# A change to a kernel

A Trainium2 kernel in raw Bass. Each change is traced through the code before it is run; then its result is given, and at the end why.

## The inputs

From the reference program:

~~~python
kernel_name = 'mk_conv_preact_d2_conv_nchw32_b2f674'
~~~

The reference program's inputs, by name, type and shape:

~~~text
x: float32 [4, 32, 512, 512]
L0_conv_kernel: float32 [5, 5]
L1_conv_pn_g: float32 [32]
L1_conv_pn_b: float32 [32]
L1_conv_k1_ln_g: float32 [16]
L1_conv_k1_ln_b: float32 [16]
L1_conv_k1_ws: float32 [16, 128]
L1_conv_k1_wb: float32 [16, 16]
L1_conv_k1_bb: float32 [16]
L1_conv_k2_ln_g: float32 [16]
L1_conv_k2_ln_b: float32 [16]
L1_conv_k2_ws: float32 [16, 128]
L1_conv_k2_wb: float32 [16, 16]
L1_conv_k2_bb: float32 [16]
L1_conv_k3_ln_g: float32 [32]
L1_conv_k3_ln_b: float32 [32]
L1_conv_k3_ws: float32 [32, 256]
L1_conv_k3_wb: float32 [32, 32]
L1_conv_k3_bb: float32 [32]
L1_conv_k4_ln_g: float32 [32]
L1_conv_k4_ln_b: float32 [32]
L1_conv_k4_ws: float32 [32, 256]
L1_conv_k4_wb: float32 [32, 32]
L1_conv_k4_bb: float32 [32]
~~~

## The kernel

This version passes the check below. Parts that the changes do not touch are left out, as marked.

~~~python
import concourse.bass as bass
from concourse import mybir
from contextlib import ExitStack
import math
import numpy as np
F32 = mybir.dt.float32
I32 = mybir.dt.int32
ALU = mybir.AluOpType
ACT = mybir.ActivationFunctionType
AX = mybir.AxisListType
P = 128
C = 32
CP = C // 2
WS = 8
NB = 8
BR = 28
FREE = WS * WS * C
RSQRT_GUESS = 1597463007.0
LAYERS = ("a", "d", "e", "z")
# ... lines 20 to 34 left out
def conv_kan_kernel(nc, x, cols, rows, ident_in, shift_in, ones_in, mask_in, centre_in, out):
    B, _, H, W = x.shape
# ... lines 37 to 47 left out
def phase1(nc, ctx, x, rows, shift_in, ones_in, mask_in, y0, gn2):
    B, _, H, W = x.shape
    NG = B * CP
    NBI, NS, LAST = conv_blocks(H)
# ... lines 52 to 54 left out
    NX, NY = 4, 2
    assert NG % 4 == 0 and NG >= 8 and NBI > NS
    xg = x.rearrange("b (c s) h w -> (b c) s h w", s=2)
    def sem(name):
        return ctx.enter_context(nc.semaphore(name))
    def lanes(r):
        return 4 if r < ROUNDS - 1 else NS - 4 * (ROUNDS - 1)
    with ExitStack() as c1:
        def sb(name, shape, dt=F32):
            return c1.enter_context(nc.sbuf_tensor(name, shape, dt))
        def pb(name, n=512):
            return c1.enter_context(nc.psum_tensor(name, [P, n], F32))
        X = [sb(f"X{k}", [P, NS, XW]) for k in range(NX)]
        Y = [sb(f"Y{k}", [P, UNITS, W]) for k in range(NY)]
# ... lines 69 to 93 left out
        x_loaded = [sem(f"x_loaded{k}") for k in range(NX)]
        y_stored = [sem(f"y_stored{k}") for k in range(NY)]
# ... lines 96 to 113 left out
        FULL = NBI - 1 - NS
# ... lines 115 to 127 left out
        def _(sp):
# ... lines 129 to 139 left out
            def load(k, n):
                for s in range(2):
                    p0 = 64 * s
                    img = xg[n, s]
                    done = x_loaded[k]
                    sp.dma_start(X[k][p0 + 2:p0 + 32, 0, 2:W + 2], img[0:BR + 2, :]).then_inc(done, 16)
                    src = bass.AP(tensor=img.tensor, offset=img.offset + (BR - 2) * W, ap=[[W, 32], [BR * W, NS - 1], [1, W]])
                    sp.dma_start(X[k][p0:p0 + 32, 1:NS, 2:W + 2], src).then_inc(done, 16)
                    src = bass.AP(tensor=img.tensor, offset=img.offset + (BR * NS - 2) * W, ap=[[W, 32], [BR * W, FULL], [1, W]])
                    sp.dma_start(X[k][p0 + 32:p0 + 64, 0:FULL, 2:W + 2], src).then_inc(done, 16)
                    sp.dma_start(X[k][p0 + 32:p0 + 34 + LAST, FULL, 2:W + 2], img[H - LAST - 2:H, :]).then_inc(done, 16)
            for k in range(NX):
                load(k, k)
            with sp.Fori(1, NG // NX) as m:
                for k in range(NX):
                    sp.wait_ge(conv_done, NX * m + k - (NX - 1))
                    load(k, NX * m + k)
            sp.wait_ge(gn2_ready, 1)
            sp.dma_start(gn2.rearrange("(o b) c k -> o (b c) k", o=1), g2o[0:1, :, :]).then_inc(gn2_stored, 16)
            sp.wait_ge(gn2_stored, 16)
        @block.gpsimd
        def _(pool):
            for k in range(NX):
                nc.gpsimd.memset(X[k][:, :, :], 0.0).then_inc(cleared, 1)
            def store(k, n):
                yn = y0[n // CP, :, n % CP]
                for q, j, r, count, height in stores():
                    row = BR * (NS * (q % 2) + 4 * r + j)
                    src = Y[k][32 * j:32 * j + height, 4 * r + q:4 * (r + count - 1) + q + 1:4, :]
                    base = yn[q // 2, row:row + height, :]
                    dst = bass.AP(tensor=base.tensor, offset=base.offset, ap=[[W, height], [4 * BR * W, count], [1, W]])
                    pool.dma_start(dst, src).then_inc(y_stored[k], 16)
# ... lines 172 to 175 left out
            for k in range(NY):
                pool.wait_ge(y_stored[k], 16 * STORES * (NG // NY))
        @block.scalar
        def _(act):
            A = nc.scalar.activation
            def sum_x(k, n):
                act.wait_ge(x_loaded[k % NX], 16 * LOADS * ((n - k % NX) // NX + 1))
# ... lines 183 to 187 left out
                A(junk[:, 0:NS, :], X[k % NX][:, :, :], ACT.Copy, accum_out=part1[k % 2][:, 0:1]).then_inc(x_summed, 1)
                act.wait_ge(x_summed, n + 1)
                A(junk[:, 0:NS, :], X[k % NX][:, :, :], ACT.Square, accum_out=part1[k % 2][:, 1:2]).then_inc(x_sums, 1)
# ... lines 191 to 219 left out
        def _(dve):
# ... lines 221 to 224 left out
            def settle():
                dve.wait_ge(v1, steps["base"] + steps["n"])
# ... lines 227 to 294 left out
            def sum_y(k, n):
                dve.wait_ge(y_ready, UNITS * (n + 1))
                dve.wait_ge(y_squared, ROUNDS * (n + 1))
                step(nc.vector.tensor_reduce(part2[:, bass.ds(2 * n, 1)], ysum[k % 2][:, :], AX.X, ALU.add))
                nc.vector.tensor_reduce(part2[:, bass.ds(2 * n + 1, 1)], ysq[k % 2][:, :], AX.X, ALU.add).then_inc(y_summed, 1)
            def group(k, n, stored, more):
                if stored is not None:
                    dve.wait_ge(y_stored[k % NY], stored)
# ... lines 303 to 345 left out
        def _(pe):
            def gate(s, value):
                pe.wait_ge(s, value)
                if not isinstance(value, int):
                    pe.sem_inc(pe_gate, 1)
# ... lines 351 to 393 left out
                             stop=True).then_inc(sums2_ready, 1)
GROUP_STEPS = 1 + 4 + 11 + 3
def phase2(nc, ctx, y0, gn2, cols, rows, ident_in, out, B, H, W, NT, TB):
    def sem(name):
        return ctx.enter_context(nc.semaphore("k_" + name))
    def sb(name, n):
        return ctx.enter_context(nc.sbuf_tensor(name, [P, n], F32))
    gtab = nc.dram_tensor("gtab", [B, P, 3], F32).ap()
# ... lines 402 to 407 stand in the diff
    anchor = [sb(f"anchor{k}", FREE) for k in range(3)]
    prod = [sb(f"prod{k}", FREE) for k in range(3)]
    ratio = {"a": sb("ratio0", FREE), "d": sb("ratio1", FREE)}
    ratio["z"], ratio["e"] = ratio["a"], ratio["d"]
    sil = {n: sb("sil" + n, FREE) for n in LAYERS}
    rstd = {n: sb("rstd" + n, 256) for n in "pazde"}
    CW = {}
    at = 0
    for n, size in (("eye", 32), ("we", 288), ("wz", 288), ("ta", 144), ("td", 144), ("gp", 1), ("bp", 1), ("ge", 1), ("be", 1),
# ... lines 417 to 422 left out
    eye = part("eye")
    wa, wd = sb("wa", 288), sb("wd", 288)
    bias_w = sb("bias_w", 32)
# ... lines 426 to 428 left out
    one = sb("one", 512)
# ... lines 430 to 434 left out
    gs, gr = sb("gs", 3), sb("gr", 3)
    dm, fb = sb("dm", 32), sb("fb", 1)
    acc = ctx.enter_context(nc.psum_tensor("acc", [P, 4, 512], F32))
    ln = ctx.enter_context(nc.psum_tensor("ln", [P, 4, 512], F32))
    WEIGHTS = {"a": wa, "d": wd, "e": part("we"), "z": part("wz")}
# ... lines 440 to 443 left out
    def each(prefix, names):
        return {n: sem(f"{prefix}_{n}") for n in names}
# ... lines 446 to 450 left out
    x_loaded = sem("x_loaded")
    xr_loaded = sem("xr_loaded")
    xn_ready = sem("xn_ready")
    centred = each("centred", "pazde")
    squared = each("squared", "pazde")
    var_ready = each("var_ready", "pazde")
    logged = each("logged", "pazde")
    rstd_ready = each("rstd_ready", "pazde")
    spread = each("spread", "pazde")
    moved = each("moved", "azde")
    u_ready = each("u_ready", "pazde")
    y_summed = sem("y_summed")
    y_ready = sem("y_ready")
    y_stored = sem("y_stored")
# ... lines 465 to 471 stand in the diff
    exponent_ready = sem("exponent_ready")
    anchor_ready = sem("anchor_ready")
    ratio_ready = sem("ratio_ready")
    prod_ready = sem("prod_ready")
    basis_used = sem("basis_used")
    ao_ready = sem("ao_ready")
    a_stored = sem("a_stored")
    ad_a_loaded = sem("ad_a_loaded")
    do_ready = sem("do_ready")
    d_stored = sem("d_stored")
    ad_d_loaded = sem("ad_d_loaded")
    ad_used = sem("ad_used")
    z_ready = sem("z_ready")
    resid_ready = sem("resid_ready")
    o_ready = sem("o_ready")
# ... lines 487 to 490 left out
    def known(t):
        return isinstance(t, int)
# ... lines 493 to 498 left out
    def used(name, t):
        return 8 * seq(name, t) + 8
    def wait(eng, s, value):
        if known(value) and value <= 0:
            return
        eng.wait_ge(s, value)
# ... lines 505 to 514 left out
    def _(sp):
        def dram(ap, offset, dims):
            return bass.AP(tensor=ap.tensor, offset=ap.offset + offset, ap=[list(d) for d in dims])
        loads = []
        def load(dst, src):
            loads.append(1)
            sp.dma_start(dst, src, allow_slow_non_contiguous=True).then_inc(w_loaded, 16)
        sp.wait_ge(stage_clear, 1)
# ... lines 523 to 552 left out
        for e in range(8):
            sp.dma_start(gtab[:, 16 * e:16 * e + 16, :], gn2).then_inc(g_stored, 16)
        sp.wait_ge(w_loaded, 16 * len(loads))
        for q in range(1, 4):
            sp.dma_start(cst[32 * q:32 * q + 32, :], cst[0:32, :]).then_inc(w_spread, 16)
        sp.wait_ge(g_stored, 128)
        ROW, HALF = CP * W, 16 * CP * W
        def image(t):
            b, r0 = t // TB, (t % TB) * 16
            return b, r0
        def load_rows(place, dst, scal, done):
            b, r0 = place
            planes = y0[b].rearrange("s c h w -> (s c) h w")
            for q in range(4):
                sp.dma_start(dst[32 * q:32 * q + 32, :].rearrange("p (r w) -> p r w", r=4),
                             planes[:, bass.ds(r0 + 4 * q, 4), :]).then_inc(done, 16)
            sp.dma_start(scal[:, :], gtab[b]).then_inc(done, 16)
        def store_y():
            for r in range(4):
                for s in range(2):
                    p0 = 32 * r + 16 * s
                    sp.dma_start(dram(ysc, s * HALF + r * ROW, [[W, 16], [4 * ROW, 4], [1, W]]),
                                 y[p0:p0 + 16, :].rearrange("p (a w) -> p a w", a=4)).then_inc(y_stored, 16)
        def load_ya():
            for g in range(4):
                sp.dma_start(ya[32 * g:32 * g + 32, :], dram(ysc, 4 * g * W, [[ROW, 32], [1, FREE]])).then_inc(ya_loaded, 16)
        def load_sa():
            for g in range(4):
                sp.dma_start(sil["a"][32 * g:32 * g + 32, :].rearrange("p (a w) -> p a w", a=4),
                             dram(ysc, g * W, [[ROW, 32], [4 * W, 4], [1, W]])).then_inc(sa_loaded, 16)
        def load_yd0():
            for s in range(2):
                sp.dma_start(view(yd0, s * W, [[2 * W, 2], [1, W]]),
                             dram(ysc, s * HALF, [[W, P], [8 * ROW, 2], [1, W]])).then_inc(yd0_loaded, 16)
        def store_a():
            for g in range(4):
                sp.dma_start(dram(asc, 4 * g * W, [[ROW, 32], [1, FREE]]), ao[32 * g:32 * g + 32, :]).then_inc(a_stored, 16)
        def store_d():
            for s in range(2):
                sp.dma_start(dram(dsc, s * HALF, [[W, P], [8 * ROW, 2], [1, W]]),
                             view(do, s * W, [[2 * W, 2], [1, W]])).then_inc(d_stored, 16)
        def load_pixels(dst, src, done):
            for q in range(4):
                for s in range(2):
                    p0 = 32 * q + 16 * s
                    sp.dma_start(dst[p0:p0 + 16, :].rearrange("p (a w) -> p a w", a=4),
                                 dram(src, s * HALF + 4 * q * ROW, [[W, 16], [ROW, 4], [1, W]])).then_inc(done, 16)
        def store_result(t):
            b, r0 = image(t)
            ov = out[b].rearrange("(c s) h w -> s c h w", s=2)
            for r in range(4):
                for s in range(2):
                    p0 = 32 * r + 16 * s
                    base = ov[s, :, bass.ds(r0 + r, 13), :]
                    dst = bass.AP(tensor=base.tensor, offset=base.offset, ap=[list(base.ap[0]), [4 * W, 4], [1, W]])
                    sp.dma_start(dst, fo[p0:p0 + 16, :].rearrange("p (a w) -> p a w", a=4)).then_inc(o_stored, 16)
        load_rows(image(0), xt, gs, x_loaded)
        def gate(s, value):
            if known(value):
                if value > 0:
                    sp.wait_ge(s, value)
# ... lines 614 to 649 stand in the diff
            if nxt:
                if cur:
                    gate(ad_used, t + 1)
                load_pixels(sil["e"], ysc, se_loaded)
        periods(sp, body)
        sp.wait_ge(o_stored, 128 * NT)
    @block.scalar
    def _(act):
        A = nc.scalar.activation
        def kan(name, t, between):
            n = seq(name, t)
            src = u[name]
            def square(i):
                wait(act, basis_used, 8 * (n - 1) + 3 * i + 1)
                wait(act, prod_ready, 5 * (n - 1) + 2 * i + 1)
                A(anchor[i][:, :], src[:, :], ACT.Square, bias=shift[:, 4 * IDX[name] + i:4 * IDX[name] + i + 1]).then_inc(exponent_ready, 1)
            def power(i):
                act.wait_ge(exponent_ready, 3 * n + {0: 1, 1: 2, 2: 3}[i])
                A(anchor[i][:, :], anchor[i][:, :], ACT.Exp, scale=-1.0).then_inc(anchor_ready, 1)
            act.wait_ge(u_ready[name], t + 1)
            square(0)
            wait(act, prod_ready, 5 * n if name == "e" and known(t) and t == 0 else 5 * (n - 1))
            A(ratio[name][:, :], src[:, :], ACT.Exp, scale=2.0, bias=shift[:, 4 * IDX[name] + 3:4 * IDX[name] + 4]).then_inc(ratio_ready, 1)
            power(0)
            between(0)
            square(1)
            between(1)
            power(1)
            between(2)
            square(2)
            between(3)
            power(2)
            between(4)
        def square_of(name, t):
            if name == "p":
                act.wait_ge(centred[name], t + 1)
                A(sq[:, :], flat(), ACT.Square).then_inc(squared[name], 1)
            else:
                act.wait_ge(moved[name], t + 1)
                A(sq[:, :], u[name][:, :], ACT.Square).then_inc(squared[name], 1)
        def root(name, t):
            act.wait_ge(var_ready[name], t + 1)
# ... lines 692 to 769 stand in the diff
    @block.vector
    def _(dve):
        TT, TS, STT = nc.vector.tensor_tensor, nc.vector.tensor_scalar, nc.vector.scalar_tensor_tensor
        steps = [0]
        def step(ins):
            steps[0] += 1
            return ins.then_inc(v2, 1)
        def settle():
            dve.wait_ge(v2, steps[0])
        def setup():
            nc.vector.memset(cst[:, :], 0.0).then_inc(stage_clear, 1)
            step(nc.vector.memset(one[:, :], 1.0))
# ... lines 782 to 785 left out
            full, e0 = sq, CW["eye"][0]
            tmp = prod[0]
            reduce = nc.vector.tensor_reduce
            step(TS(c32[:, :], eye, 1.0 / 32, None, ALU.subtract))
# ... lines 790 to 812 left out
            step(nc.vector.tensor_copy(view(bias_w, 0, wide), view(cst, CW["cd"][0], [[1, 2], [0, 2], [2, 8]])))
# ... lines 814 to 821 left out
            for n in LAYERS:
                for k, power in FACTORS:
                    w = WEIGHTS[n][:, 32 * k:32 * k + 32]
                    step(TS(w, w, math.exp(power), None, ALU.mult))
            settle()
            nc.vector.tensor_copy(half[:, 0:1], half[:, 0:1]).then_inc(w_ready, 1)
        def normalise_x(t):
            dve.wait_ge(x_loaded, 80 * (t + 1))
# ... lines 830 to 835 stand in the diff
            dve.wait_ge(s_ready["a"], t + 1)
            TS(ao[:, :], acc[:, :, :].rearrange("p a w -> p (a w)"), part("ca"), None, ALU.add).then_inc(ao_ready, 1)
        def evacuate_out(t):
            dve.wait_ge(basis_used, used("z", t))
            dve.wait_ge(resid_ready, 2 * t + 2)
            TS(fo[:, :], acc[:, :, :].rearrange("p a w -> p (a w)"), fb[:, 0:1], None, ALU.add).then_inc(o_ready, 1)
        def residual_weights(t):
            dve.wait_ge(xr_loaded, 80 * (t + 1))
            TS(dm[:, :], eye, gr[:, 2:3], None, ALU.mult).then_inc(resid_ready, 1)
            TT(fb[:, :], gr[:, 1:2], cbias[:, 3:4], ALU.add).then_inc(resid_ready, 1)
        def flat():
            return ln[:, :, :].rearrange("p a w -> p (a w)")
        def move(name, t):
            dve.wait_ge(centred[name], t + 1)
            if not known(t) or t >= 1:
                dve.wait_ge(anchor_ready, 3 * seq(name, t - 1) + 3)
            nc.vector.tensor_copy(u[name][:, :], flat()).then_inc(moved[name], 1)
        def apply(name, t):
            dve.wait_ge(spread[name], t + 1)
            if name == "p":
                TT(xt[:, :], xt[:, :], flat(), ALU.mult).then_inc(u_ready["p"], 1)
                return
            dve.wait_ge(squared[name], t + 1)
            STT(out=u[name][:, :], in0=u[name][:, :], scalar=gain[:, IDX[name]:IDX[name] + 1], in1=flat(), op0=ALU.mult,
# ... lines 860 to 870 stand in the diff
        def transpose_out(t):
            dve.wait_ge(basis_used, used("d", t))
            wait(dve, ad_used, t)
            for q in range(4):
                nc.vector.transpose(view(do, 1024 * (q // 2) + 256 * (q % 2), [[16, 16], [512, 2], [1, 16]]), acc[:, q, :]).then_inc(do_ready, 1)
        def products(name, t, between):
            n = seq(name, t)
            e = ratio[name]
            plan = ((anchor[0], 1, 0, 6 - 8), (None, 1, 1, 8 - 8), (anchor[1], 2, 2, 5 - 8), (None, 2, 0, 2), (anchor[2], 3, 1, 3))
            dve.wait_ge(ratio_ready, n + 1)
            for p, (src, ready, slot, free) in enumerate(plan):
                if src is None:
                    dve.wait_ge(prod_ready, 5 * n + p)
                    src = prod[plan[p - 1][2]]
                else:
                    dve.wait_ge(anchor_ready, 3 * n + ready)
                wait(dve, basis_used, 8 * n + free)
# ... lines 888 to 957 stand in the diff
        periods(dve, body)
    @block.tensor
    def _(pe):
        MM = nc.tensor.matmul
        last = [None]
        def gate(s, value):
            if known(value):
                if value > 0:
                    pe.wait_ge(s, value)
            else:
                pe.wait_ge(s, value)
                pe.sem_inc(pe_gate, 1)
        def ring(reader):
            if last[0] is not None:
                gate(*last[0])
            last[0] = reader
        def tiles(dst, weights, src, start=True, stop=True):
            for q in range(4):
                for j in range(4):
                    ins = MM(dst[32 * j:32 * j + 32, q, :], weights[32 * q:32 * q + 32, :],
                             src[32 * q:32 * q + 32, 512 * j:512 * j + 512], start=start, stop=stop, skip_group_check=True)
            return ins
        def centre(name, t):
            ring((squared[name] if name == "p" else moved[name], t + 1))
            tiles(ln, CENTRE[name], SRC[name]).then_inc(centred[name], 1)
        def variance(name, t):
            ring((logged[name], t + 1))
            gate(squared[name], t + 1)
            for h in range(2):
                for a in range(4):
                    g = 32 * a
                    ins = MM(ln[g:g + 32, 0, 0:256], MEANS[name][:, 32 * h:32 * h + 32], sq[:, 512 * a + 256 * h:512 * a + 256 * h + 256],
                             start=(h == 0), stop=(h == 1), skip_group_check=True)
            ins.then_inc(var_ready[name], 1)
        def spread_out(name, t):
            ring((u_ready[name], t + 1))
            gate(rstd_ready[name], t + 1)
            for i in range(4):
                for a in range(4):
                    g = 32 * a
                    b = (a + i) % 4
                    q, bank = (a, b) if name == "p" else (b, a)
                    for k in range(2):
                        ins = MM(ln[32 * q:32 * q + 32, bank, 256 * k:256 * k + 256],
# ... lines 1002 to 1011 stand in the diff
                if k in (0, 3, 6):
                    gate(anchor_ready, 3 * n + k // 3 + 1)
                    src = anchor[k // 3]
                else:
# ... lines 1016 to 1026 stand in the diff
            elif name == "e":
                gate(y_ready, t + 1)
            elif name == "a":
                gate(ya_loaded, 64 * (t + 1))
            elif name == "d":
                gate(yd_ready, 2 * (t + 1))
            else:
                gate(xn_ready, t + 1)
            centre(name, t)
        def sum_y(t):
# ... lines 1037 to 1061 stand in the diff
                if k == 3 and nxt:
# ... lines 1063 to 1137 stand in the diff
        spread_out("p", 0)
        periods(pe, body)
RATIO_MAX = 1e30
FACTORS = ((1, 6.0), (2, 10.0), (5, -2.0), (7, -6.0))
def pack(inputs):
    g = {k: np.asarray(v) for k, v in inputs.items()}
    f = np.float32
    cols = np.zeros((P, N_COLS), f)
    perm = np.array([2 * c + s for s in range(2) for c in range(CP)])
    for n, (name, k) in enumerate((("a", "k1"), ("d", "k2"), ("e", "k3"), ("z", "k4"))):
        ws, wb, bb = g[f"L1_conv_{k}_ws"], g[f"L1_conv_{k}_wb"], g[f"L1_conv_{k}_bb"]
        at = n * W_COLS
        if name in "ad":
            block = ws.reshape(16, 16, NB).transpose(2, 1, 0).reshape(P, 16)
# ... lines 1152 to 1197 left out
    return np.eye(P, dtype=np.float32), shifts, ones, mask, centre
def kernel(**inputs):
# ... lines 1200 to 1203 left out
    eye, shifts, ones, mask, centre = constants(x.shape[2], x.shape[3])
# ... lines 1205 to 1212 left out
~~~

## The check

Each version is built for the chip and then run in the instruction-level simulator with its race detector on. The run must end, and the outputs must be finite and agree with the reference within bounds. A version can fail by a data race, a semaphore race, a deadlock, NaN or inf, wrong values, a read of memory that it has not written, or a refusal by the build. The simulator fills memory that was never written with NaN and refuses most reads of bytes that still belong to an earlier tile. The race detector takes semaphore waits and drains, with what follows from them, as order. Queue order serves between TensorE's matmuls and transposes, except in the row-tile case below; on another engine it does not order a compute instruction's write after an earlier compute instruction's read, whatever the distance. It also counts as data races, when nothing orders them, two engines on one PSUM bank and 32-partition quadrant, reads included; two matmuls from different row tiles of one tiling mode into one bank and quadrant; and two Pool instructions in which different Q7 cores both read or both write the same 16 partitions, the cores being counted from each operand's start partition. A wait on an engine's compute instruction covers its earlier compute instructions. Most reads of SBUF or PSUM bytes last written under another tensor's name are refused, padding included.

## Change 1, to the kernel above

~~~diff
--- before.py
+++ after.py
@@ -402,6 +402,8 @@
     ysc = nc.dram_tensor("ysc", [2, 16, CP, W], F32).ap()
     asc = nc.dram_tensor("asc", [2, 16, CP, W], F32).ap()
     dsc = nc.dram_tensor("dsc", [2, 16, CP, W], F32).ap()
+    zsc = nc.dram_tensor("zsc", [P, FREE], F32).ap()
+    ydsc = nc.dram_tensor("ydsc", [P, FREE], F32).ap()
     xt, fo, sq, y, ya, yd0, yd, z = (sb(n, FREE) for n in ("xt", "fo", "sq", "y", "ya", "yd0", "yd", "z"))
     ao, do, ad_d, ad_a = ya, yd0, yd0, z
     u = {n: sb("u" + n, FREE) for n in LAYERS}
@@ -465,7 +467,10 @@
     ya_loaded = sem("ya_loaded")
     yd0_loaded = sem("yd0_loaded")
     yd_ready = sem("yd_ready")
-    flipped = each("flipped", "dz")
+    z_stored = sem("z_stored")
+    yd_stored = sem("yd_stored")
+    sz_loaded = sem("sz_loaded")
+    sd_loaded = sem("sd_loaded")
     sa_loaded = sem("sa_loaded")
     se_loaded = sem("se_loaded")
     s_ready = each("s_ready", "adez")
@@ -614,36 +619,52 @@
             else:
                 sp.wait_ge(s, value)
                 sp.sem_inc(sp_gate, 1)
+        def load_turned(dst, src, done):
+            for q in range(4):
+                sp.dma_start(dst[32 * q:32 * q + 32, :].rearrange("p (a w) -> p a w", a=4),
+                             dram(src, q * W, [[FREE, 32], [32 * FREE, 4], [1, W]])).then_inc(done, 16)
         def body(t, prev, cur, nxt, nxt2):
             if prev:
+                gate(z_ready, t)
+                sp.dma_start(zsc, z[:, :]).then_inc(z_stored, 16)
+                gate(z_stored, 16 * t)
+                load_turned(sil["z"], zsc, sz_loaded)
                 gate(o_stored, 128 * (t - 1))
                 load_rows(image(t - 1), fo, gr, xr_loaded)
-            if cur:
-                gate(ao_ready, t + 1)
-                store_a()
             if nxt:
                 gate(y_ready, t + 2)
                 if cur:
                     gate(se_loaded, 128 * (t + 1))
                 store_y()
-                if nxt2:
-                    load_rows(image(t + 2), xt, gs, x_loaded)
-                if cur:
-                    gate(a_stored, 64 * (t + 1))
+            if cur:
+                gate(ao_ready, t + 1)
+                store_a()
+            if nxt:
                 gate(y_stored, 128 * (t + 2))
-                load_ya()
                 load_sa()
                 gate(ad_used, t)
                 load_yd0()
+                if cur:
+                    gate(a_stored, 64 * (t + 1))
+                load_ya()
+                if nxt2:
+                    load_rows(image(t + 2), xt, gs, x_loaded)
             if cur:
                 if prev:
                     gate(moved["z"], t)
                 gate(a_stored, 64 * (t + 1))
                 load_pixels(ad_a, asc, ad_a_loaded)
+            if nxt:
+                gate(yd_ready, 2 * (t + 2))
+                sp.dma_start(ydsc, yd[:, :]).then_inc(yd_stored, 16)
+            if cur:
                 gate(do_ready, 4 * (t + 1))
                 store_d()
                 gate(d_stored, 32 * (t + 1))
                 load_pixels(ad_d, dsc, ad_d_loaded)
+            if nxt:
+                gate(yd_stored, 16 * (t + 2))
+                load_turned(sil["d"], ydsc, sd_loaded)
             if prev:
                 gate(o_ready, t)
                 store_result(t - 1)
@@ -692,78 +713,79 @@
             A(rstd[name][:, :], ln[:, 0, 0:256], ACT.Ln, bias=eps[:, 0:1]).then_inc(logged[name], 1)
             act.wait_ge(logged[name], t + 1)
             A(rstd[name][:, :], rstd[name][:, :], ACT.Exp, scale=-0.5).then_inc(rstd_ready[name], 1)
-        def silu(name, src, t):
-            if name in "dz" and (not known(t) or t >= 1):
-                act.wait_ge(basis_used, used(name, t - 1))
-            A(sil[name][:, :], src, ACT.Silu).then_inc(s_ready[name], 1)
+        def silu(name, t):
+            A(sil[name][:, :], sil[name][:, :], ACT.Silu).then_inc(s_ready[name], 1)
         def flat():
             return ln[:, :, :].rearrange("p a w -> p (a w)")
-        def kan_a(t, prev):
+        def silus(t, prev, cur, nxt):
+            if cur:
+                act.wait_ge(sd_loaded, 64 * (t + 1))
+                silu("d", t)
+                act.wait_ge(se_loaded, 128 * (t + 1))
+                silu("e", t)
+            if nxt:
+                act.wait_ge(sa_loaded, 64 * (t + 2))
+                silu("a", t + 1)
+            if prev:
+                act.wait_ge(sz_loaded, 64 * t)
+                silu("z", t - 1)
+            act.preload_act_table_set("natural_log_exp_and_others")
+        def skip(between):
+            for k in range(5):
+                between(k)
+        def phase_a(t, prev, cur, nxt, nxt2):
             def between(k):
-                if k == 0:
+                if k == 0 and cur:
                     square_of("e", t)
-                if k == 1:
+                if k == 2 and cur:
                     root("e", t)
+            if cur:
+                kan("a", t, between)
+            else:
+                skip(between)
+        def phase_d(t, prev, cur, nxt, nxt2):
+            def between(k):
+                if k == 1 and prev:
+                    square_of("z", t - 1)
                 if k == 2 and prev:
-                    square_of("z", t - 1)
-                if k == 3 and prev:
                     root("z", t - 1)
-            kan("a", t, between)
-        def kan_d(t, nxt):
+                if k == 3:
+                    silus(t, prev, cur, nxt)
+            if cur:
+                kan("d", t, between)
+            else:
+                skip(between)
+        def phase_z(t, prev, cur, nxt, nxt2):
             def between(k):
                 if k == 1 and nxt:
                     square_of("a", t + 1)
-                if k == 2 and nxt:
+                if k == 3 and nxt:
                     root("a", t + 1)
-            kan("d", t, between)
-        def silus(t, prev, cur):
-            if cur:
-                act.wait_ge(flipped["d"], t + 1)
-                silu("d", flat(), t)
-                act.wait_ge(sa_loaded, 64 * (t + 1))
-                silu("a", sil["a"][:, :], t)
-                act.wait_ge(se_loaded, 128 * (t + 1))
-                silu("e", sil["e"][:, :], t)
             if prev:
-                act.wait_ge(flipped["z"], t)
-                silu("z", flat(), t - 1)
-        def kan_z(t, nxt):
+                kan("z", t - 1, between)
+            else:
+                skip(between)
+        def phase_e(t, prev, cur, nxt, nxt2):
             def between(k):
                 if k == 0 and nxt:
                     square_of("d", t + 1)
-                if k == 2 and nxt:
+                if k == 1 and nxt:
                     root("d", t + 1)
-            kan("z", t - 1, between)
-        def kan_e(t, nxt2):
-            def between(k):
-                if k == 1 and nxt2:
+                if k == 2 and nxt2:
                     square_of("p", t + 2)
-                if k == 2 and nxt2:
+                if k == 3 and nxt2:
                     root("p", t + 2)
-            kan("e", t, between)
+            if cur:
+                kan("e", t, between)
+            else:
+                skip(between)
         def body(t, prev, cur, nxt, nxt2):
-            silus(t, prev, cur)
-            if cur:
-                kan_a(t, prev)
-                kan_d(t, nxt)
-            else:
-                if prev:
-                    square_of("z", t - 1)
-                    root("z", t - 1)
-                if nxt:
-                    square_of("a", t + 1)
-                    root("a", t + 1)
-            if prev:
-                kan_z(t, nxt)
-            elif nxt:
-                square_of("d", t + 1)
-                root("d", t + 1)
-            if cur:
-                kan_e(t, nxt2)
-            elif nxt2:
-                square_of("p", t + 2)
-                root("p", t + 2)
+            phase_a(t, prev, cur, nxt, nxt2)
+            phase_d(t, prev, cur, nxt, nxt2)
+            phase_z(t, prev, cur, nxt, nxt2)
+            phase_e(t, prev, cur, nxt, nxt2)
         act.wait_ge(w_ready, 1)
+        act.preload_act_table_set("natural_log_exp_and_others")
         square_of("p", 0)
         root("p", 0)
         periods(act, body)
@@ -830,6 +852,8 @@
             TS(xt[:, :], xt[:, :], gs[:, 0:1], gs[:, 1:2], ALU.mult, ALU.add).then_inc(xn_ready, 1)
         def evacuate_z(t):
             dve.wait_ge(basis_used, used("e", t))
+            if not known(t) or t >= 1:
+                dve.wait_ge(z_stored, 16 * t)
             TS(z[:, :], acc[:, :, :].rearrange("p a w -> p (a w)"), cbias[:, 2:3], None, ALU.add).then_inc(z_ready, 1)
         def evacuate_a(t):
             dve.wait_ge(basis_used, used("a", t))
@@ -860,11 +884,15 @@
                 op1=ALU.mult).then_inc(u_ready[name], 1)
         def evacuate_y(t):
             dve.wait_ge(y_summed, t + 1)
-            wait(dve, y_stored, 128 * t)
+            if not known(t) or t >= 1:
+                dve.wait_ge(centred["e"], t)
+                dve.wait_ge(y_stored, 128 * t)
             TS(y[:, :], flat(), part("bp"), None, ALU.add).then_inc(y_ready, 1)
         def transpose_yd(t):
             dve.wait_ge(yd0_loaded, 32 * (t + 1))
-            wait(dve, s_ready["d"], t)
+            if not known(t) or t >= 1:
+                dve.wait_ge(centred["d"], t)
+                dve.wait_ge(yd_stored, 16 * t)
             for r in range(2):
                 nc.vector.transpose(yd[:, 1024 * r:1024 * r + 1024],
                                     view(yd0, 1024 * r, [[16, 32], [512, 2], [1, 16]])).then_inc(yd_ready, 1)
@@ -888,70 +916,72 @@
                 STT(out=prod[slot][:, :], in0=e[:, :], scalar=RATIO_MAX, in1=src[:, :], op0=ALU.min,
                     op1=ALU.mult).then_inc(prod_ready, 1)
                 between(p)
-        def phase_a(t, prev, nxt):
+        def skip(between):
+            for k in range(5):
+                between(k)
+        def phase_a(t, prev, cur, nxt, nxt2):
             def between(k):
-                if k == 1:
+                if k == 0 and prev:
+                    evacuate_z(t - 1)
+                if k == 0 and cur:
+                    move("e", t)
+                if k == 2 and cur:
                     apply("e", t)
+                if k == 4 and nxt:
+                    evacuate_y(t + 1)
+            if cur:
+                products("a", t, between)
+            else:
+                skip(between)
+        def phase_d(t, prev, cur, nxt, nxt2):
+            def between(k):
+                if k == 0 and cur:
+                    evacuate_a(t)
+                if k == 1 and prev:
+                    move("z", t - 1)
+                if k == 2 and nxt:
+                    transpose_yd(t + 1)
                 if k == 3 and prev:
                     apply("z", t - 1)
-            products("a", t, between)
-            evacuate_a(t)
-        def phase_d(t, prev, nxt):
+            if cur:
+                products("d", t, between)
+            else:
+                skip(between)
+        def phase_z(t, prev, cur, nxt, nxt2):
             def between(k):
+                if k == 0 and cur:
+                    transpose_out(t)
                 if k == 1 and nxt:
                     move("a", t + 1)
-                    transpose_yd(t + 1)
                 if k == 3 and nxt:
                     apply("a", t + 1)
                 if k == 3 and prev:
                     residual_weights(t - 1)
-            products("d", t, between)
-            transpose_out(t)
-        def phase_z(t, nxt):
+            if prev:
+                products("z", t - 1, between)
+            else:
+                skip(between)
+        def phase_e(t, prev, cur, nxt, nxt2):
             def between(k):
+                if k == 0 and prev:
+                    evacuate_out(t - 1)
+                if k == 0 and nxt2:
+                    normalise_x(t + 2)
                 if k == 1 and nxt:
                     move("d", t + 1)
-                if k == 3 and nxt:
+                if k == 2 and nxt:
                     apply("d", t + 1)
-            products("z", t - 1, between)
-            evacuate_out(t - 1)
-        def phase_e(t, nxt, nxt2):
-            def between(k):
-                if k == 3 and nxt2:
+                if k == 4 and nxt2:
                     apply("p", t + 2)
-            if nxt2:
-                normalise_x(t + 2)
-            products("e", t, between)
+            if cur:
+                products("e", t, between)
+            else:
+                skip(between)
         def body(t, prev, cur, nxt, nxt2):
-            if prev:
-                evacuate_z(t - 1)
-            if cur:
-                move("e", t)
-            if nxt:
-                evacuate_y(t + 1)
-            if prev:
-                move("z", t - 1)
-            if cur:
-                phase_a(t, prev, nxt)
-                phase_d(t, prev, nxt)
-            else:
-                if nxt:
-                    move("a", t + 1)
-                    transpose_yd(t + 1)
-                    apply("a", t + 1)
-                if prev:
-                    apply("z", t - 1)
-                    residual_weights(t - 1)
-            if prev:
-                phase_z(t, nxt)
-            elif nxt:
-                move("d", t + 1)
-                apply("d", t + 1)
-            if cur:
-                phase_e(t, nxt, nxt2)
-            elif nxt2:
-                normalise_x(t + 2)
-                apply("p", t + 2)
+            phase_a(t, prev, cur, nxt, nxt2)
+            phase_d(t, prev, cur, nxt, nxt2)
+            phase_z(t, prev, cur, nxt, nxt2)
+            phase_e(t, prev, cur, nxt, nxt2)
         setup()
         normalise_x(0)
         apply("p", 0)
@@ -1002,10 +1032,7 @@
                                  spread_w[g:g + 32, 128 * k + 32 * b:128 * k + 32 * b + 32], rstd[name][g:g + 32, :], start=True,
                                  stop=True, skip_group_check=True)
             ins.then_inc(spread[name], 1)
-        def flip(name, src, t):
-            ring((s_ready[name], t + 1))
-            tiles(ln, eye, src).then_inc(flipped[name], 1)
-        def kan(name, t, between):
+        def kan(name, t, between, others):
             n = seq(name, t)
             w = WEIGHTS[name]
             for k in range(NB):
@@ -1016,11 +1043,13 @@
                     p = (1, 2, 4, 5, 7).index(k)
                     gate(prod_ready, 5 * n + p + 1)
                     src = prod[p % 3]
-                tiles(acc, w[:, 32 * k:32 * k + 32], src, start=False, stop=(k == NB - 1)).then_inc(basis_used, 1)
+                if k == NB - 1:
+                    others()
+                tiles(acc, w[:, 32 * k:32 * k + 32], src, start=(k == 0), stop=(k == NB - 1)).then_inc(basis_used, 1)
                 between(k)
-        def base(name, t, start=True):
+        def base(name, t):
             gate(s_ready[name], t + 1)
-            return tiles(acc, WEIGHTS[name][:, 256:288], sil[name], start=start, stop=False)
+            return tiles(acc, WEIGHTS[name][:, 256:288], sil[name], start=False, stop=False)
         def centre_of(name, t):
             if name == "z":
                 gate(z_ready, t + 1)
@@ -1037,25 +1066,47 @@
             ring((y_ready, t + 1))
             gate(u_ready["p"], t + 1)
             tiles(ln, c32g, xt).then_inc(y_summed, 1)
-        def phase_a(t, prev, nxt):
-            base("a", t)
+        def skip(between):
+            for k in range(NB):
+                between(k)
+        def phase_a(t, prev, cur, nxt, nxt2):
             def between(k):
-                if k == 0:
+                if k == 0 and cur:
+                    centre_of("e", t)
+                if k == 2 and cur:
                     variance("e", t)
-                if k == 2:
+                if k == 4 and cur:
                     spread_out("e", t)
-                if k == 3 and prev:
+                if k == 5 and nxt:
+                    sum_y(t + 1)
+            def others():
+                base("a", t)
+            if cur:
+                if prev:
+                    gate(z_ready, t)
+                kan("a", t, between, others)
+            else:
+                skip(between)
+        def phase_d(t, prev, cur, nxt, nxt2):
+            def between(k):
+                if k == 0 and prev:
+                    centre_of("z", t - 1)
+                if k == 2 and prev:
                     variance("z", t - 1)
-                if k == 5 and prev:
+                if k == 4 and prev:
                     spread_out("z", t - 1)
-            kan("a", t, between)
-        def phase_d(t, prev, nxt):
-            gate(ao_ready, t + 1)
-            base("d", t)
-            for q in range(4):
-                for j in range(4):
-                    MM(acc[32 * j:32 * j + 32, q, :], bias_w[32 * q:32 * q + 32, :], one[32 * q:32 * q + 32, :], start=False,
-                       stop=False, skip_group_check=True)
+            def others():
+                for q in range(4):
+                    for j in range(4):
+                        MM(acc[32 * j:32 * j + 32, q, :], bias_w[32 * q:32 * q + 32, :], one[32 * q:32 * q + 32, :], start=False,
+                           stop=False, skip_group_check=True)
+                base("d", t)
+            if cur:
+                gate(ao_ready, t + 1)
+                kan("d", t, between, others)
+            else:
+                skip(between)
+        def phase_z(t, prev, cur, nxt, nxt2):
             def between(k):
                 if k == 1 and nxt:
                     centre_of("a", t + 1)
@@ -1063,75 +1114,50 @@
                     variance("a", t + 1)
                 if k == 5 and nxt:
                     spread_out("a", t + 1)
-            kan("d", t, between)
-        def phase_z(t, nxt):
-            gate(resid_ready, 2 * t)
-            tiles(acc, dm, fo, start=True, stop=False)
-            base("z", t - 1, start=False)
+            def others():
+                gate(resid_ready, 2 * t)
+                tiles(acc, dm, fo, start=False, stop=False)
+                base("z", t - 1)
+            if prev:
+                if cur:
+                    gate(do_ready, 4 * (t + 1))
+                kan("z", t - 1, between, others)
+            else:
+                skip(between)
+        def phase_e(t, prev, cur, nxt, nxt2):
             def between(k):
                 if k == 0 and nxt:
                     centre_of("d", t + 1)
                 if k == 2 and nxt:
                     variance("d", t + 1)
-                if k == 4 and nxt:
+                if k == 3 and nxt:
                     spread_out("d", t + 1)
-            kan("z", t - 1, between)
-        def phase_e(t, prev, nxt2):
-            if prev:
-                gate(o_ready, t)
-            base("e", t)
-            gate(ad_a_loaded, 128 * (t + 1))
-            tiles(acc, eye, ad_a, start=False, stop=False)
-            gate(ad_d_loaded, 128 * (t + 1))
-            tiles(acc, eye, ad_d, start=False, stop=False).then_inc(ad_used, 1)
-            def between(k):
-                if k == 1 and nxt2:
+                if k == 4 and nxt2:
                     centre_of("p", t + 2)
-                if k == 3 and nxt2:
+                if k == 5 and nxt2:
                     variance("p", t + 2)
-                if k == 5 and nxt2:
+                if k == 6 and nxt2:
                     spread_out("p", t + 2)
-            kan("e", t, between)
+            def others():
+                base("e", t)
+                gate(ad_a_loaded, 128 * (t + 1))
+                tiles(acc, eye, ad_a, start=False, stop=False)
+                gate(ad_d_loaded, 128 * (t + 1))
+                tiles(acc, eye, ad_d, start=False, stop=False).then_inc(ad_used, 1)
+            if cur:
+                gate(do_ready, 4 * (t + 1))
+                if prev:
+                    gate(o_ready, t)
+                kan("e", t, between, others)
+            else:
+                skip(between)
         def body(t, prev, cur, nxt, nxt2):
-            if not known(t) or t <= NT - 2:
+            if not known(t):
                 last[0] = (u_ready["p"], t + 2)
-            if cur:
-                gate(yd_ready, 2 * (t + 1))
-                flip("d", yd, t)
-                centre_of("e", t)
-            if nxt:
-                sum_y(t + 1)
-            if prev:
-                gate(z_ready, t)
-                flip("z", z, t - 1)
-                centre_of("z", t - 1)
-            if cur:
-                phase_a(t, prev, nxt)
-                phase_d(t, prev, nxt)
-            else:
-                if prev:
-                    variance("z", t - 1)
-                    spread_out("z", t - 1)
-                if nxt:
-                    centre_of("a", t + 1)
-                    variance("a", t + 1)
-                    spread_out("a", t + 1)
-            if prev:
-                if cur:
-                    gate(do_ready, 4 * (t + 1))
-                phase_z(t, nxt)
-            elif nxt:
-                centre_of("d", t + 1)
-                variance("d", t + 1)
-                spread_out("d", t + 1)
-            if cur:
-                if not prev:
-                    gate(do_ready, 4 * (t + 1))
-                phase_e(t, prev, nxt2)
-            elif nxt2:
-                centre_of("p", t + 2)
-                variance("p", t + 2)
-                spread_out("p", t + 2)
+            phase_a(t, prev, cur, nxt, nxt2)
+            phase_d(t, prev, cur, nxt, nxt2)
+            phase_z(t, prev, cur, nxt, nxt2)
+            phase_e(t, prev, cur, nxt, nxt2)
         pe.wait_ge(w_ready, 1)
         centre_of("p", 0)
         variance("p", 0)
~~~

### Trace

1. The hunks in order.
- DRAM `zsc` and `ydsc` are added, `[P, FREE]` each, one copy apiece.
- `flipped` goes; `z_stored`, `yd_stored`, `sz_loaded`, `sd_loaded` come.
- SP: `load_turned` loads `sil["z"]` and `sil["d"]` from DRAM; `store_y`, `store_a`, `load_ya` and `load_rows(xt)` are reordered.
- ScalarE: silus run in place, inside `phase_d`, `between(3)`; the phases are reshuffled and table sets preloaded.
- VectorE: `evacuate_z` waits `z_stored`; `evacuate_y` and `transpose_yd` get new waits; work moves into `between` slots.
- TensorE: `flip` goes; `start=(k == 0)` opens each `acc` group; base work moves before k=7; the reset of `last[0]` is now only for unknown t.

2. Periods. `periods` is left out; the indices fit t=-1 (nxt and nxt2 only), t=0 (cur, no prev), a middle loop, then the tail.

3. Does `phase_a` stall? DVE product 0, then `move("e")` waits `centred`, given by PE after k=0. PE k=2 needs prod_ready 5n+2, which DVE gives before its `between(2)`. ACT `root("e")` at `between(2)` follows `power(1)`, so product 2 has its anchor. PE k=4 needs 5n+3, then spreads; DVE applies, then does product 3; PE k=5 needs 5n+4, then `sum_y`; DVE `evacuate_y` follows product 4, which needs ACT's third anchor and basis 8n+3. It closes.

4. Does `phase_e` stall? ACT `square_of("p")` at `between(2)` needs `centred["p"]` after PE k=4, which needs prod_ready 5n+3, that is products 0..2 with anchors 0 and 1. `root("p")` needs PE k=5, that is product 3, made from prod and no third anchor. `power(2)` then frees PE k=6. It closes. `root("d")` at `between(1)` needs PE k=2 and products 0..1, which need only anchor 0. It closes too.

5. Do the silus stall ACT? They need `sa_loaded` 64(t+2) and `sz_loaded` 64t from SP's body t. SP first passes z_ready, y_ready t+2 and ao_ready t+1. The last is DVE's `evacuate_a` at `phase_d` k=0, after product 0 of d, whose anchor is made by `power(0)`. All precede ACT's `between(3)`. It closes.

6. `acc` groups. k=0 starts bank q with row tile q, and later terms add. Evacuations are gated by z_ready, ao_ready, do_ready and o_ready in the four phases. At the last body without cur, `centre_of("z")` has waited z_ready. Row tile q keeps to bank q, so no bank is shared by row tiles in `tiles`.

7. `zsc`. The store of z for tile t-1 in body t must follow the reads of `zsc` for tile t-2. ACT waited `sz_loaded` 64(t-1) in body t-1, before its anchors for e(t-1). PE's e(t-1) needs those, `evacuate_z(t-1)` waits it, and SP waits z_ready t. Closed by `gate(z_ready, t)`. `ad_a` aliases z, but `gate(z_stored, 16 * t)` comes before its load.

8. `ysc` reuse. Readers for tile t are the loads of ya, sa, yd0 and se. ya is waited by PE, yd0 by DVE, and sa by ACT in body t-1; each leads into y_ready t+2. se is closed by `gate(se_loaded, 128 * (t + 1))`.

9. `yd` and `sil["d"]`. `transpose_yd(t+1)` waits centred d t+1 and `yd_stored` 16(t+1), so both readers of the old `yd` are done. `load_turned(sil["d"])` follows d_stored, which follows do_ready and used("d", t), so base d has read its buffer. On DVE, `transpose_out` writes the bytes `transpose_yd` read; its wait on d's last basis covers that through product 4. These close.

10. `ydsc`. Body t-1 does `gate(yd_stored, 16 * (t + 1))` and `load_turned(sil["d"], ydsc, sd_loaded)` for tile t. Body t then does `gate(yd_ready, 2 * (t + 2))` and `dma_start(ydsc, yd[:, :])`. Does anything wait for the four reads before the new write? The only wait on `sd_loaded` is ACT's `wait_ge(sd_loaded, 64 * (t + 1))` in `between(3)` of kan d in body t. yd_ready for tile t+1 comes at DVE's `between(2)` of products d. Product 2 needs anchor 1 (`power(1)`), issued before ACT's `between(3)`.

11. Take t=0. SP body -1 issues the turned reads of tile 0. In body 0 SP waits y_ready 2, se_loaded 128, ao_ready 1, y_stored 256, a_stored 64 and yd_ready 4. s_ready d first reaches PE before k=7 of d, after all of these. do_ready, which would carry it, is gated after the `ydsc` store. No semaphore chain starts at `sd_loaded`.

12. Could the later se_loaded and y_stored waits cover the reads because all run on SP's queue? The Trainium skill's DMA page says completion is not FIFO per issuing engine and gives the completion semaphore as the author's ordering. It also says a strongly ordered increment lands after earlier writes of that SDMA engine. With 16 engines on both DMAs, that could cover the reads on silicon. The check, however, counts semaphore waits and what follows from them. So a write-after-read race on `ydsc` stands, in body 0 already; whether the detector credits the strong order is uncertain.

13. `last[0]`. In the loop's last phase `spread_out("p", t + 2)` leaves `(u_ready["p"], t + 3)` with t the loop's value. The old reset also ran for known t up to NT-2; the new one is `if not known(t)`. If the tail begins at a known t=NT-2, its first `ring` waits on an expression of the finished loop. Should that register read NT-2, the wait is NT+1, while `u_ready["p"]` ends at NT: a hang. `periods` and the value after exit are not printed, so this is possible, and it comes after the loop.

14. Ranking. The unordered rewrite of `ydsc` comes in the first full body and has no closing line. The stale `ring` value would bite only in the tail, or at the build. The phase interleavings themselves close. The forecast is a data race on DRAM `ydsc`, with the tail hang as the rival.

Verdict before the run: it fails with a data race (chance of passing: 22 in 100).

### Result

The version passed the check.

## Why change 1 passed

A near version deadlocked:

~~~text
DeadlockException: Deadlock detected!
simulate(): machine quiescent with 7 timeline(s) still parked — deadlock:
  Core 0: SP waits for DVE, DVE waits for ACT, ACT waits for SP.
  The program has branches, so an instruction said to be still to come may never run.
  Core 0: SP is stuck at I-4792 (DMACopy, kernel.py:594): k_ao_ready (Sem193) is 0 and must be >= 1. DVE I-5977 (TensorScalarPtr, kernel.py:861) would add 1, but comes 3 instructions after I-5973, where DVE is stuck; 3 more instructions would add to it.
[cut]
~~~

From that version to this one (the hunks that bear on the fault; 6 others are left out):

~~~diff
--- before.py
+++ after.py
@@ -740,6 +740,4 @@
                 if k == 2 and cur:
                     root("e", t)
-                if k == 4:
-                    silus(t, prev, cur, nxt)
             if cur:
                 kan("a", t, between)
@@ -752,4 +750,6 @@
                 if k == 2 and prev:
                     root("z", t - 1)
+                if k == 3:
+                    silus(t, prev, cur, nxt)
             if cur:
                 kan("d", t, between)
@@ -1033,5 +1033,5 @@
                                  stop=True, skip_group_check=True)
             ins.then_inc(spread[name], 1)
-        def kan(name, t, between):
+        def kan(name, t, between, others):
             n = seq(name, t)
             w = WEIGHTS[name]
@@ -1044,9 +1044,11 @@
                     gate(prod_ready, 5 * n + p + 1)
                     src = prod[p % 3]
-                tiles(acc, w[:, 32 * k:32 * k + 32], src, start=False, stop=(k == NB - 1)).then_inc(basis_used, 1)
+                if k == NB - 1:
+                    others()
+                tiles(acc, w[:, 32 * k:32 * k + 32], src, start=(k == 0), stop=(k == NB - 1)).then_inc(basis_used, 1)
                 between(k)
-        def base(name, t, start=True):
+        def base(name, t):
             gate(s_ready[name], t + 1)
-            return tiles(acc, WEIGHTS[name][:, 256:288], sil[name], start=start, stop=False)
+            return tiles(acc, WEIGHTS[name][:, 256:288], sil[name], start=False, stop=False)
         def centre_of(name, t):
             if name == "z":
@@ -1093,12 +1096,13 @@
                 if k == 4 and prev:
                     spread_out("z", t - 1)
-            if cur:
-                gate(ao_ready, t + 1)
-                base("d", t)
+            def others():
                 for q in range(4):
                     for j in range(4):
                         MM(acc[32 * j:32 * j + 32, q, :], bias_w[32 * q:32 * q + 32, :], one[32 * q:32 * q + 32, :], start=False,
                            stop=False, skip_group_check=True)
-                kan("d", t, between)
+                base("d", t)
+            if cur:
+                gate(ao_ready, t + 1)
+                kan("d", t, between, others)
             else:
                 skip(between)
~~~

The tightest place is ACT's `silus`, which waits `sa_loaded` at `64 * (t + 2)`. SP issues that load only after `gate(ao_ready, t + 1)`. `ao_ready` comes from `evacuate_a(t)`, after product 0 of d, which needs ACT's ratio and `power(0)` of d.

The near version called `silus` at `k == 4` of `phase_a`, before `kan("d")`. At t=0 the message shows the cycle: SP stuck on `k_ao_ready`, DVE waiting for ACT, ACT waiting for SP. The waits of DVE (likely `ratio_ready`) and ACT (likely `sa_loaded`) are read from the code. The passing version calls `silus` at `if k == 3:` of `phase_d`, when that ratio and anchor are already issued.

That move needs a partner. ACT's `square_of("z", t - 1)` at k=1 and `root` at k=2 depend on PE's `between(0)` and `between(2)` in d. A leading `base("d", t)` would hold PE at `s_ready["d"]` before both (not run). `if k == NB - 1: others()` puts it after them, with `start=(k == 0)` opening the bank.

The rule is from the code: in-order instruction streams must leave no cycle of semaphore waits.

On a chip. No chip run of this version is shown, and a pass in the simulator leaves that open.

The trace in hindsight. Step 12 went wrong. Step 11 rightly found no chain from `sd_loaded`, but step 12 let the race stand while conceding that strong ordering might cover it, without testing that cover. `load_turned(sil["d"], ydsc, sd_loaded)` is issued before `load_pixels(sil["e"], ysc, se_loaded)`, and the next body passes `gate(se_loaded, 128 * (t + 1))` before storing `ydsc`. Outer dims of 32 and 16 partitions give k = 16 for both, on the same rings. The Trainium skill's DMA page says a later descriptor's completion on one queue guarantees that earlier ones finished reading, and that the increment lands after earlier writes of that engine. This is likely what the detector credits.

Step 5 closed the near version's cycle correctly, but no step set the place of `base("d", t)` before k=7 against ACT's `square_of("z", t - 1)`.

Step 13's tail hang is not in the passing version; the lines that would settle its register value are left out.

To carry over. When work that waits for a load is moved between phases, trace the load's own gates back to the engine being moved, and check that the consumer of its result does not block that engine's earlier waits. Before calling a DRAM scratch rewrite unordered, look for a waited later DMA on the same queue and the same engines.
